# A change to a kernel

A Trainium2 kernel in raw Bass. Each change is traced through the code before it is run; then its result is given, and at the end why.

## The inputs

From the reference program:

~~~python
kernel_name = 'mk_conv_attn_hybrid_d2_conv_nchw256_r4_d4c63b'
~~~

The reference program's inputs, by name, type and shape:

~~~text
x: float32 [4, 64, 16, 16]
L0_conv_proj1_w: float32 [64, 64]
L0_conv_proj1_b: float32 [64]
L0_conv_conv0_w: float32 [64, 1, 5, 5]
L0_conv_conv0_b: float32 [64]
L0_conv_inproj_w: float32 [64, 64]
L0_conv_inproj_b: float32 [64]
L0_conv_dw_w: float32 [64, 1, 3, 3]
L0_conv_dw_b: float32 [64]
L0_conv_ln_g: float32 [64]
L0_conv_ln_b: float32 [64]
L0_conv_off_w: float32 [64, 144]
L0_conv_off_b: float32 [144]
L0_conv_mask_w: float32 [64, 72]
L0_conv_mask_b: float32 [72]
L0_conv_outproj_w: float32 [64, 64]
L0_conv_outproj_b: float32 [64]
L0_conv_conv_w: float32 [64, 64]
L0_conv_conv_b: float32 [64]
L0_conv_proj2_w: float32 [64, 64]
L0_conv_proj2_b: float32 [64]
L1_attn_att_w: float32 [192]
L1_attn_z_w: float32 [64, 128]
L1_attn_z_b: float32 [64]
L1_attn_r_w: float32 [64, 128]
L1_attn_r_b: float32 [64]
L1_attn_f_w: float32 [64, 128]
L1_attn_f_b: float32 [64]
L1_ffn_router_w: float32 [8, 64]
L1_ffn_w1: float32 [8, 64, 64]
L1_ffn_b1: float32 [8, 64]
L1_ffn_w2: float32 [8, 64, 64]
L1_ffn_b2: float32 [8, 64]
~~~

## The kernel

This version passes the check below. Parts that the changes do not touch are left out, as marked.

~~~python
from contextlib import ExitStack
import concourse.bass as bass
from concourse import mybir
ALU = mybir.AluOpType
ACT = mybir.ActivationFunctionType
AX_X = mybir.AxisListType.X
F32 = mybir.dt.float32
BF16 = mybir.dt.bfloat16
I32 = mybir.dt.int32
P = 128
B, C, H, W = 4, 64, 16, 16
BL = 2
BH = B // BL
HW = H * W
N = BL * HW
IT = HW // P
G, GC, K3 = 8, 8, 3
NPT = K3 * K3
XL = 4
XQ = W // XL
XG = XL * G
VW = XL * C
OM = 3 * G * NPT
E = 8
EP = E // 2
K5 = 5
UP, HP = W + 4, W + 2
VP = W + 4
# ... lines 29 to 35 stand in the diff
QB = 4
PARTS = 3
FIELDS = [
    ("proj1", P), ("w5", 25), ("w3", 9), ("b_proj1", 1), ("b_conv0", 1), ("b_dw", 1), ("g_ln", 1), ("b_ln", 1),
    ("eps", 1), ("one", 1), ("minus_one", 1), ("b_proj2", 1), ("b_outproj", 1), ("b_conv", 1), ("wb", 1), ("wc", 1),
    ("b_z", 1), ("b_r", 1), ("b_f", 1), ("b1", EP), ("later", 2), ("ident2", C),
    ("ident", P), ("wa", BH), ("center", P), ("mean", P),
    ("inproj", C), ("offmask", OM), ("b_row", C + OM),
    ("outproj_t", P), ("conv", P), ("proj2", P), ("proj2_t", P),
    ("zx", P), ("za", P), ("rx", P), ("ra", P), ("fx", P), ("fa", P),
    ("w1", EP * BH * P), ("w2", EP * C), ("router", BH * E), ("b2", C), ("pick", EP * P), ("rank", E),
    ("base", 2 * NPT * XL), ("grid", W),
]
COL = {}
# ... lines 50 to 55 left out
def conv_attn_moe(nc, A_x, A_w, v_dram, out):
    ctx = ExitStack()
    with ctx:
        def sb(name, shape, dt=F32):
            return ctx.enter_context(nc.sbuf_tensor(name, shape, dt))
        def sem(name):
            return ctx.enter_context(nc.semaphore(name))
        wts = sb("wts", [P, NCOL])
        def w(name, a=0, b=None, p0=0, p1=P):
            at, width = COL[name]
            return wts[p0:p1, at + a:at + (width if b is None else b)]
# ... lines 67 to 71 left out
        ident4 = sb("ident4", [P, TILE])
        center4 = sb("center4", [P, 2, C])
# ... lines 74 to 85 left out
        upad = sb("upad", [P, BL, UP, UP])
        acc5 = sb("acc5", [P, BL, HW])
        hpad = sb("hpad", [P, BL, HP, HP])
        h_dense = sb("h_dense", [P, BL, HW])
        acc3 = sb("acc3", [P, BL, HW])
        sq = sb("sq", [P, BL, HW])
        lnv = sb("lnv", [P, BL, HW])
        rstd = sb("rstd", [P, BL, HW])
        xn = sb("xn", [P, BL, HW])
        x1 = sb("x1", [P, BL, HW])
        v_tok = sb("v_tok", [P, BL, VW])
        v_win = sb("v_win", [P, BL, K5, VWX * C])
# ... lines 98 to 103 left out
        hat = sb("hat", [P, BL, K3, 2, NPT * XG])
# ... lines 105 to 107 left out
        ym = sb("ym", [P, BL, K3, NPT * XG])
        terms = sb("terms", [P, BL, K3, K3, NPT * XG])
        diag_room = terms[:, :, :, :, :].rearrange("p b x y c -> p (b x y c)")
        diag5 = diag_room[:, 0:PE5 * TILE].rearrange("p (k n) -> p k n", k=PE5)
        diag3 = diag_room[:, PE5 * TILE:(PE5 + PE3) * TILE].rearrange("p (k n) -> p k n", k=PE3)
        prod = sb("prod", [P, BL, K5, K5, VW])
        tap_room = prod[:, :, :, :, :].rearrange("p b y x c -> p b (y x c)")
        by_tap5 = tap_room[:, :, 0:TG * HW].rearrange("p b (r n) -> p b r n", r=TG)
        by_tap3 = tap_room[:, :, TG * HW:2 * TG * HW].rearrange("p b (r n) -> p b r n", r=TG)
# ... lines 117 to 124 left out
        s_v = sb("s_v", [P, W * C])
# ... lines 126 to 189 left out
        both = sb("both", [P, BL, NT, E])
# ... lines 191 to 198 left out
        ps = ctx.enter_context(nc.psum_tensor("ps", [P, BL * QB, 512], F32))
        def bank(bl, i):
            return ps[:, bl * QB + i, :]
# ... lines 202 to 207 left out
        diag5_set = sem("diag5_set")
        ident4_set = sem("ident4_set")
        center4_cleared = sem("center4_cleared")
        center4_set = sem("center4_set")
        diag3_set = sem("diag3_set")
        cenh_set = sem("cenh_set")
        half_set = sem("half_set")
        pick_set = sem("pick_set")
        b2_step = sem("b2_step")
# ... lines 217 to 223 stand in the diff
        out5_act = sem("out5_act")
        out5_dve = sem("out5_dve")
        out3_act = sem("out3_act")
        out3_dve = sem("out3_dve")
        xb_ready = sem("xb_ready")
        conv5_done = sem("conv5_done")
        h_ready = sem("h_ready")
        h_copied = sem("h_copied")
        combos_done = sem("combos_done")
        combos_copied = sem("combos_copied")
        d1_done = sem("d1_done")
        v_done = sem("v_done")
        v_copied = sem("v_copied")
        sq1_done = sem("sq1_done")
        var1_done = sem("var1_done")
        ln1_done = sem("ln1_done")
        rstd1_done = sem("rstd1_done")
        xn_done = sem("xn_done")
# ... lines 242 to 324 left out
        rall_step = [sem(f"rall_step{bl}") for bl in range(BL)]
        route_step = [sem(f"route_step{bl}") for bl in range(BL)]
        v_stored = [sem(f"v_stored{bl}") for bl in range(BL)]
        v_windowed = [sem(f"v_windowed{bl}") for bl in range(BL)]
        slow_loaded = [sem(f"slow_loaded{bl}") for bl in range(BL)]
        def grid(ap):
            return ap.rearrange("p (y x) -> p y x", y=H)
        def tokens(tile, bl, bh, xl):
            p0, p1_ = half(bh)
# ... lines 334 to 341 stand in the diff
            return ps[:, bl * QB + 2:bl * QB + 4, :].rearrange("p b (k c) -> p (b k) c", k=2)
        def off_ps(bl):
            return om_ps(bl)[:, :, 0:2 * NPT * G].rearrange("p x (q g) -> p q x g", g=G)
        def msk_ps(bl):
            return om_ps(bl)[:, :, 2 * NPT * G:OM].rearrange("p x (q g) -> p q x g", g=G)
        def points(ap):
            return ap.rearrange("p (q x g) -> p q x g", x=XL, g=G)
        def a5_rows(bl, first, last):
            i, at = (0, first) if first < AR else (1, first - AR)
            return bank(bl, i)[:, at * K5 * XG:(at + last - first) * K5 * XG].rearrange(
                "p (y x c) -> p y x c", x=K5, c=XG)
        block = ctx.enter_context(nc.Block())
        @block.sync
        def _(sp):
# ... lines 356 to 362 left out
            for bl in range(BL):
                sp.wait_ge(v_copied, bl + 1)
                for bh in range(BH):
                    p0, p1_ = half(bh)
                    inside = v_dram[BL * bh + bl, 2:2 + H, 2:2 + W, :].rearrange("y (q x) c -> y q (x c)", q=XQ)
                    sp.dma_start(inside, v_tok[p0:p1_, bl, :]).then_inc(v_stored[bl], 16)
                sp.wait_ge(v_stored[bl], 16 * BH)
                for dy in range(K5):
                    for bh in range(BH):
                        p0, p1_ = half(bh)
                        rows = bass.AP(v_dram.tensor, v_dram[BL * bh + bl, dy].offset,
                                       [[VP * C, H], [VW, XQ], [1, VWX * C]])
                        sp.dma_start(v_win[p0:p1_, bl, dy, :], rows).then_inc(v_windowed[bl], 16)
# ... lines 376 to 380 left out
        def _(pool):
            g = nc.gpsimd
            g.memset(upad[:, :, :, :], 0.0).then_inc(pads_zero, 1)
            g.memset(ones[:, :], 1.0).then_inc(ones_set, 1)
            g.memset(hpad[:, :, :, :], 0.0).then_inc(pads_zero, 1)
            g.memset(zeros[:, :], 0.0).then_inc(zeros_set, 1)
            g.memset(center4[:, :, :], -1.0 / C).then_inc(center4_cleared, 1)
# ... lines 388 to 390 left out
            g.tensor_tensor(diag3[:, :, :], ident4[:, :].unsqueeze(1).broadcast_to([P, PE3, TILE]),
                            w("w3", 0, PE3).unsqueeze(2).broadcast_to([P, PE3, TILE]), ALU.mult).then_inc(diag3_set, 1)
            pool.wait_ge(center4_cleared, 1)
            blocks = center4[:, :, :].rearrange("p i c -> p (i c)")
            own = bass.AP(blocks.tensor, blocks.offset, [list(blocks.ap[0]), [C + TILE, 2], [1, TILE]])
            g.tensor_scalar(own, ident4[:, :].unsqueeze(1).broadcast_to([P, 2, TILE]), -1.0 / C, None,
                            ALU.add).then_inc(center4_set, 1)
            for i, name in enumerate(("b_r", "b_f")):
                g.tensor_scalar(half_rf[:, i:i + 1], w(name), 0.5, None, ALU.mult).then_inc(half_set, 1)
            g.tensor_scalar(cenh[:, :], w("center"), 0.5, None, ALU.mult).then_inc(cenh_set, 1)
            g.tensor_scalar(xb[:, :, :], x_in[:, :, :], w("b_proj2"), None, ALU.add).then_inc(xb_ready, 1)
# ... lines 402 to 413 left out
            def side_terms(bl):
                pool.wait_ge(ym_done, bl + 1)
                pool.wait_ge(hats_done, 2 * bl + 2)
                g.tensor_tensor(terms[:, bl, K3 - 1, :, :], ym[:, bl, :, :],
                                hat[:, bl, K3 - 1, 0, :].unsqueeze(1).broadcast_to([P, K3, NPT * XG]),
                                ALU.mult).then_inc(side_terms_done, 1)
            def merge(bl):
                for dy in range(MERGED[bl]):
                    pool.wait_ge(prod_done, K5 * bl + dy + 1)
                    into = prod[:, bl, dy, 0:2, :]
                    g.tensor_tensor(into, into, prod[:, bl, dy, 3:5, :], ALU.add).then_inc(merge_done, 1)
            for bl in range(BL):
                side_terms(bl)
            for bl in range(BL):
# ... lines 428 to 430 left out
                with pool.If(is_far > 0):
# ... lines 432 to 438 left out
                    g.tensor_tensor(points(pos), points(pos), base, ALU.add)
                    pool.drain()
                    g0 = COL["grid"][0]
                    def hats(dst, axis, coordinate):
                        at = wts[:, bass.ds(g0 + coordinate, 1)].broadcast_to([P, NPT * XG])
                        g.tensor_tensor(dst, s_pos[:, bl, axis, :], at, ALU.subtract)
                        pool.drain()
                        g.tensor_scalar(s_min[:, :], dst, 0.0, None, ALU.min)
                        pool.drain()
                        g.tensor_scalar(dst, dst, 0.0, None, ALU.max)
                        pool.drain()
                        g.tensor_tensor(dst, s_min[:, :], dst, ALU.subtract)
                        pool.drain()
                        g.tensor_scalar(dst, dst, 1.0, 0.0, ALU.add, ALU.max)
                        pool.drain()
                    with pool.Fori(0, H) as y:
                        for bh in range(BH):
                            p0, p1_ = half(bh)
                            row = v_dram[BL * bh + bl].rearrange("y x c -> y (x c)")[bass.ds(y + 2, 1),
                                                                                      2 * C:(2 + W) * C]
                            pool.dma_start(s_v[p0:p1_, :], row.broadcast_to([64, W * C])).then_inc(slow_loaded[bl], 16)
                        hats(s_hy[:, :], 1, y)
                        pool.wait_ge(slow_loaded[bl], 16 * BH * (y + 1))
                        g.tensor_tensor(s_hy[:, :], s_hy[:, :], prob[:, bl, :], ALU.mult)
                        pool.drain()
                        with pool.Fori(0, W) as x:
                            hats(s_hx[:, :], 0, x)
                            g.tensor_tensor(s_hx[:, :], s_hx[:, :], s_hy[:, :], ALU.mult)
                            pool.drain()
                            for a, b, n in ((0, 4, 4), (0, 2, 2), (0, 1, 1), (0, 8, 1)):
                                into = s_hx[:, a * XG:(a + n) * XG]
                                g.tensor_tensor(into, into, s_hx[:, b * XG:(b + n) * XG], ALU.add)
                                pool.drain()
                            g.tensor_tensor(
# ... lines 473 to 476 left out
                                .broadcast_to([P, XL, G, GC]), ALU.mult)
                            pool.drain()
                            g.tensor_tensor(s_out[:, :], s_out[:, :], s_term[:, :], ALU.add)
                            pool.drain()
                    g.tensor_tensor(samp[:, bl, :].rearrange("p (x c) -> p x c", c=GC),
                                    s_out[:, :].rearrange("p (x c) -> p x c", c=GC),
                                    rsum[:, bl, :].unsqueeze(2).broadcast_to([P, XG, GC]), ALU.mult)
                    pool.drain()
                g.memset(slow_mark[:, bl:bl + 1], 0.0).then_inc(slow_done, 1)
            for bl in range(BL):
                pool.wait_ge(x2_done, bl + 1)
                pool.wait_ge(t2_done, bl + 1)
                g.tensor_tensor(base_out[:, bl, :], t2[:, bl, :], x2[:, bl, :], ALU.add).then_inc(base_done, 1)
            for bl in range(BL):
# ... lines 491 to 493 left out
                for step in range(3):
                    if step:
                        pool.wait_ge(rall_step[bl], step)
                    to = rall[:, bl, :].unsqueeze(2) if n == 1 else rsums[:, bl, :, 0:n]
                    g.tensor_tensor(to, left[:, :, 0:n], left[:, :, n:2 * n], ALU.add).then_inc(
# ... lines 499 to 502 left out
        def _(act):
            a = nc.scalar
            LN_EXP = "natural_log_exp_and_others"
            act.dma_start(wts[:, CUTS[0]:CUTS[1]], A_w[:, CUTS[0]:CUTS[1]]).then_inc(w_loaded[0], 16)
            for i in (2, 4):
                act.dma_start(wts[:, CUTS[i]:CUTS[i + 1]], A_w[:, CUTS[i]:CUTS[i + 1]]).then_inc(w_loaded[i], 16)
            a.preload_act_table(ACT.Gelu)
            act.wait_ge(w_loaded[0], 16)
            act.wait_ge(pads_zero, 1)
            for bl in range(BL):
                act.wait_ge(proj1_done, bl + 1)
# ... lines 514 to 541 stand in the diff
                a.activation(x1[:, bl, :], xn[:, bl, :], ACT.Gelu, bias=w("b_ln"),
                             scale=w("g_ln")).then_inc(x1_done, 1)
            a.preload_act_table_set(LN_EXP)
            def hats(bl):
                act.wait_ge(off_done, bl + 1)
                a.activation(lg[:, bl, :, :].rearrange("p q (x g) -> p q x g", g=G), msk_ps(bl),
                             ACT.Copy).then_inc(lg_copied, 1)
                a.activation(points(o_abs[:, bl, :]), off_ps(bl), ACT.Abs).then_inc(abs_done, 1)
                def far_hats(axis, done):
                    off = off_ps(bl)[:, axis * NPT:(axis + 1) * NPT]
                    a.activation(points(hat[:, bl, 2, axis, :]), off, ACT.Relu).then_inc(done, 1)
                    a.activation(points(hat[:, bl, 0, axis, :]), off, ACT.Relu, scale=-1.0).then_inc(done, 1)
                far_hats(1, hats_y_done)
                if bl:
                    act.wait_ge(abs_done, bl + 1)
                    a.activation(hat[:, bl, 1, :, :].rearrange("p c n -> p (c n)"), o_abs[:, bl, :], ACT.Identity,
                                 bias=w("one"), scale=-1.0).then_inc(near_hat[bl], 1)
# ... lines 559 to 564 left out
            def over(bl):
                act.wait_ge(abs_done, bl + 1)
                a.activation(s_pos[:, bl, :, :].rearrange("p c n -> p (c n)"), o_abs[:, bl, :], ACT.Relu,
                             bias=w("minus_one"), accum_out=over_sum[:, bl:bl + 1]).then_inc(over_done, 1)
            def samples(bl):
                act.wait_ge(sT_done, bl + 1)
                a.activation(samp_t[:, bl, :].rearrange("p (q x) -> p x q", x=XL),
                             bank(bl, 0)[:, 0:HW].rearrange("p (x q) -> p x q", x=XL), ACT.Copy).then_inc(sT_copied, 1)
            def copy_tokens(bl):
                act.wait_ge(xtok_done, bl + 1)
                both_it = bank(bl, 2).rearrange("p (t c) -> p t c", t=IT)
                a.activation(a_col[:, bl, :, :], both_it[:, :, P:P + BH], ACT.Copy).then_inc(acol_copied, 1)
                a.activation(xh_tok[:, bl, :, :], both_it[:, :, 0:P], ACT.Copy).then_inc(xtok_copied, 1)
            def softmax_exp(bl):
                act.wait_ge(nbias_done, bl + 1)
                for bh in range(BH):
                    for it in range(IT):
                        a.activation(pr[:, bl, bh * IT + it, :], bank(bl, bh)[:, it * HW:(it + 1) * HW], ACT.Exp,
                                     bias=nbias[:, bl, it, bh:bh + 1],
                                     accum_out=prsum[:, bl, it, bh:bh + 1]).then_inc(exp_done, 1)
            def copy_turned(bl):
                act.wait_ge(pT_done, 2 * bl + 1)
                a.activation(prT[:, bl, 0, :], bank(bl, 0), ACT.Copy).then_inc(pT_copied_act, 1)
            def copy_att(bl):
                act.wait_ge(att_done, bl + 1)
                a.activation(att[:, bl, :], bank(bl, 2)[:, HW:2 * HW], ACT.Copy).then_inc(att_copied, 1)
            def gates(bl):
                act.wait_ge(gates_done, 2 * bl + 1)
                a.activation(rt[:, bl, :], bank(bl, 3)[:, HW:2 * HW], ACT.Tanh, bias=half_rf[:, 0:1],
                             scale=0.5).then_inc(r_done, 1)
                a.activation(zt[:, bl, :], bank(bl, 3)[:, 0:HW], ACT.Tanh, bias=w("b_z")).then_inc(z_done, 1)
                act.wait_ge(gates_done, 2 * bl + 2)
                a.activation(ft[:, bl, :], bank(bl, 2)[:, 0:HW], ACT.Tanh, bias=half_rf[:, 1:2],
# ... lines 598 to 604 left out
            square(0, bank(0, 3)[:, 0:HW], sq2, t0_done, sq2_done)
            inverse_std(0, lnv2, rstd2, var2_done, ln2_done, rstd2_done)
            square(1, bank(1, 3)[:, 0:HW], sq2, t0_done, sq2_done)
            inverse_std(1, lnv2, rstd2, var2_done, ln2_done, rstd2_done)
# ... lines 609 to 620 left out
            square(0, bank(0, 0)[:, 0:HW], sq3, d3_done, sq3_done)
            a.preload_act_table_set(LN_EXP)
            square(1, bank(1, 0)[:, 0:HW], sq3, d3_done, sq3_done)
            for bl in range(BL):
                inverse_std(bl, lnv3, rstd3, var3_done, ln3_done, rstd3_done)
# ... lines 626 to 629 left out
            for ep in range(EP):
                for bl in range(BL):
                    act.wait_ge(hid_done, ep * BL + bl + 1)
                    a.activation(h_act[:, bl, ep, :], hid_bank(bl, ep), ACT.Gelu,
                                 bias=w("b1", ep, ep + 1)).then_inc(gelu_done, 1)
        @block.vector
        def _(dve):
            v = nc.vector
            v.memset(idle[:, :], 0.0).then_inc(idle_set, 1)
            dve.wait_ge(w_loaded[0], 16)
            v.tensor_tensor(ident4[:, :], w("ident2", 0, TILE), w("ident2", TILE, C), ALU.add).then_inc(ident4_set, 1)
# ... lines 641 to 653 stand in the diff
                    if i:
                        dve.wait_ge(b_row_step, 2 * i)
                    v.tensor_copy(b_row_part[:, i, :], left).then_inc(b_row_step, 1)
                    dve.wait_ge(b_row_step, 2 * i + 1)
                    v.scalar_tensor_tensor(out=b_row_rest[:, i, :], in0=b_row_part[:, i, :],
                                           scalar=w("later", i, i + 1, 0, PARTS), in1=left, op0=ALU.mult,
                                           op1=ALU.add).then_inc(b_row_step, 1)
# ... lines 661 to 687 stand in the diff
                v.tensor_tensor(b_oc[:, :], bank(0, 3)[:, P:P + 1], w("b_conv"), ALU.add)
                v.tensor_copy(w2c[:, :], bank(0, 3)[:, 2 * P:3 * P]).then_inc(combos_copied, 1)
            normed1(0)
            copy_combos()
            normed1(1)
            for bl in range(BL):
                dve.wait_ge(v_done, bl + 1)
                v.tensor_copy(v_tok[:, bl, :], bank(bl, 0)[:, 0:VW]).then_inc(v_copied, 1)
            def softmax(bl):
# ... lines 697 to 703 left out
                if bl == 0:
                    dve.wait_ge(abs_done, bl + 1)
                    v.tensor_scalar(hat[:, bl, 1, :, :].rearrange("p c n -> p (c n)"), o_abs[:, bl, :], -1.0, 1.0,
                                    ALU.mult, ALU.add).then_inc(near_hat[bl], 1)
            def masked_hats(bl):
# ... lines 709 to 711 left out
                v.tensor_tensor(ym[:, bl, :, :], hat[:, bl, :, 1, :],
                                prob[:, bl, :].unsqueeze(1).broadcast_to([P, K3, NPT * XG]),
                                ALU.mult).then_inc(ym_done, 1)
            def window_terms(bl, jx):
# ... lines 716 to 718 left out
                v.tensor_tensor(terms[:, bl, jx, :, :], ym[:, bl, :, :],
                                hat[:, bl, jx, 0, :].unsqueeze(1).broadcast_to([P, K3, NPT * XG]),
                                ALU.mult).then_inc(terms_done, 1)
            def mask_sums(bl):
                v.tensor_reduce(psum_p[:, bl, :], prob[:, bl, :].rearrange("p (q x) -> p x q", q=NPT), AX_X,
                                ALU.add).then_inc(psum_done, 1)
# ... lines 725 to 727 left out
            def products(bl, dy):
                if dy == 0:
                    dve.wait_ge(v_windowed[bl], 16 * BH * K5)
                    dve.wait_ge(a5_done, bl + 1)
                row = v_win[:, bl, dy, 0:VW]
                win = bass.AP(row.tensor, row.offset, [list(row.ap[0]), [C, K5], [GC, XG], [1, GC]])
                v.tensor_tensor(prod[:, bl, dy, :, :].rearrange("p d (x c) -> p d x c", c=GC), win,
                                a5_rows(bl, dy, dy + 1)[:, 0].unsqueeze(3).broadcast_to([P, K5, XG, GC]),
                                ALU.mult).then_inc(prod_done, 1)
            def merge_last():
                dve.wait_ge(prod_done, K5 * BL)
                into = prod[:, 1, K5 - 1, 0:2, :]
                v.tensor_tensor(into, into, prod[:, 1, K5 - 1, 3:5, :], ALU.add).then_inc(last_merged, 1)
# ... lines 741 to 743 left out
            def normalise(bl):
                dve.wait_ge(sum_done, bl + 1)
                dve.wait_ge(rsum_done, 1)
                v.tensor_tensor(samp[:, bl, :].rearrange("p (x c) -> p x c", c=GC),
                                bank(bl, 2)[:, 0:VW].rearrange("p (x c) -> p x c", c=GC),
                                rsum[:, bl, :].unsqueeze(2).broadcast_to([P, XG, GC]), ALU.mult).then_inc(samp_done, 1)
            def gate_u(bl):
                dve.wait_ge(attn0_done, bl + 1)
                dve.wait_ge(u_ready, bl + 1)
                dve.wait_ge(combos_copied, 1)
                v.scalar_tensor_tensor(out=grid(zu[:, bl, :]), in0=grid(bank(bl, 2)[:, 0:HW]), scalar=b_oc[:, 0:1],
                                       in1=upad[:, bl, 2:2 + H, 2:2 + W], op0=ALU.add,
                                       op1=ALU.mult).then_inc(zu_done, 1)
            def copy_t0(bl):
                dve.wait_ge(t0_done, bl + 1)
                dve.wait_ge(xb_ready, 1)
                v.tensor_tensor(t0[:, bl, :], bank(bl, 0)[:, 0:HW], xb[:, bl, :], ALU.add).then_inc(t0_copied, 1)
            def normed2(bl):
                dve.wait_ge(rstd2_done, bl + 1)
                v.tensor_tensor(xh[:, bl, :], bank(bl, 3)[:, 0:HW], rstd2[:, bl, :], ALU.mult).then_inc(xh_done, 1)
                dve.wait_ge(xh_done, bl + 1)
                v.tensor_scalar(q[:, bl, :], xh[:, bl, :], w("wc"), w("wb"), ALU.mult, ALU.add).then_inc(q_done, 1)
            def score_max(bl):
# ... lines 767 to 772 left out
                v.tensor_tensor(a_max[:, bl, :, :], smax[:, bl, :, :], a_col[:, bl, :, :],
                                ALU.add).then_inc(amax_done, 1)
# ... lines 775 to 777 left out
            def t0_xh(bl):
                dve.wait_ge(t0_copied, bl + 1)
                dve.wait_ge(xh_done, bl + 1)
                v.scalar_tensor_tensor(out=t0h[:, bl, :], in0=xh[:, bl, :], scalar=0.5, in1=t0[:, bl, :], op0=ALU.mult,
                                       op1=ALU.add).then_inc(t0h_done, 1)
            def inverse_rows(bl):
                for bh in range(BH):
# ... lines 785 to 787 left out
                    for it in range(IT):
                        v.tensor_scalar(norm[:, bl, bh * IT + it, :], w("ident"), prinv[:, bl, it, bh:bh + 1], None,
                                        ALU.mult).then_inc(norm_done, 1)
# ... lines 791 to 793 left out
            def gated(bl):
                dve.wait_ge(r_done, bl + 1)
                v.scalar_tensor_tensor(out=rx_[:, bl, :], in0=rt[:, bl, :], scalar=0.5, in1=xh[:, bl, :], op0=ALU.mult,
                                       op1=ALU.mult).then_inc(rx_done, 1)
                dve.wait_ge(rx_done, bl + 1)
                dve.wait_ge(t0h_done, bl + 1)
                v.tensor_tensor(gsum[:, bl, :], rx_[:, bl, :], t0h[:, bl, :], ALU.add).then_inc(gsum_done, 1)
                dve.wait_ge(z_done, bl + 1)
                dve.wait_ge(f_done, bl + 1)
                v.scalar_tensor_tensor(out=fz_[:, bl, :], in0=ft[:, bl, :], scalar=1.0, in1=zt[:, bl, :], op0=ALU.add,
                                       op1=ALU.mult).then_inc(fz_done, 1)
                dve.wait_ge(fz_done, bl + 1)
                dve.wait_ge(gsum_done, bl + 1)
                v.scalar_tensor_tensor(out=t2[:, bl, :], in0=fz_[:, bl, :], scalar=0.5, in1=gsum[:, bl, :],
                                       op0=ALU.mult, op1=ALU.add).then_inc(t2_done, 1)
            def normed3(bl):
                dve.wait_ge(rstd3_done, bl + 1)
                v.tensor_tensor(x2[:, bl, :], bank(bl, 0)[:, 0:HW], rstd3[:, bl, :], ALU.mult).then_inc(x2_done, 1)
# ... lines 812 to 854 left out
            def routed(build, *outside):
                for bl in range(BL):
                    for signal in outside:
                        dve.wait_ge(signal, bl + 1)
                    if steps[0]:
                        dve.wait_ge(route_step[bl], steps[0])
                    build(bl).then_inc(route_step[bl], 1)
                steps[0] += 1
# ... lines 863 to 866 left out
            steps = [0]
# ... lines 868 to 872 left out
            routed(lambda b: v.scalar_tensor_tensor(out=r1[:, b, :, :], in0=rsub[:, b, :, :], scalar=0.0, in1=rank,
                                                    op0=ALU.is_equal, op1=ALU.mult), rsub_done)
            routed(lambda b: v.tensor_reduce(k1[:, b, :], r1[:, b, :, :], AX_X, ALU.max))
            routed(lambda b: v.tensor_tensor(p1[:, b, :, :], rank, over_e(k1, b), ALU.is_equal))
            routed(lambda b: v.scalar_tensor_tensor(out=rest[:, b, :, :], in0=p1[:, b, :, :], scalar=-1e30,
                                                    in1=rsub[:, b, :, :], op0=ALU.mult, op1=ALU.add))
            routed(lambda b: v.tensor_reduce(m2[:, b, :], rest[:, b, :, :], AX_X, ALU.max))
            routed(lambda b: v.tensor_tensor(e2[:, b, :, :], rest[:, b, :, :], over_e(m2, b), ALU.is_equal))
            routed(lambda b: v.tensor_tensor(r2[:, b, :, :], e2[:, b, :, :], rank, ALU.mult))
            routed(lambda b: v.tensor_reduce(k2[:, b, :], r2[:, b, :, :], AX_X, ALU.max))
            routed(lambda b: v.tensor_tensor(p2[:, b, :, :], rank, over_e(k2, b), ALU.is_equal))
            routed(lambda b: v.tensor_tensor(both[:, b, :, :], p1[:, b, :, :], p2[:, b, :, :], ALU.add))
            routed(lambda b: v.tensor_tensor(csel[:, b, :, :], both[:, b, :, :], rexp[:, b, :, :], ALU.mult),
                   rexp_done)
            routed(lambda b: v.tensor_reduce(tot[:, b, :], csel[:, b, :, :], AX_X, ALU.add))
            routed(lambda b: v.scalar_tensor_tensor(out=guard[:, b, :], in0=rall[:, b, :], scalar=1e-12,
                                                    in1=tot[:, b, :], op0=ALU.mult, op1=ALU.max), rall_done)
            routed(lambda b: v.reciprocal(tinv[:, b, :], guard[:, b, :]))
            routed(lambda b: v.tensor_tensor(comb[:, b, :, :], csel[:, b, :, :], over_e(tinv, b), ALU.mult))
# ... lines 892 to 895 left out
            for bl in range(BL):
                dve.wait_ge(route_step[bl], steps[0])
# ... lines 898 to 903 left out
            for ep in range(EP):
                for bl in range(BL):
# ... lines 906 to 910 left out
                    v.tensor_tensor(h_cmb[:, bl, ep % 2, :], h_act[:, bl, ep, :], bank(bl, 2),
                                    ALU.mult).then_inc(hcmb_done, 1)
            for bl in range(BL):
                dve.wait_ge(y_done, (EP - 1) * BL + bl + 1)
                dve.wait_ge(base_done, bl + 1)
                v.tensor_tensor(res[:, bl, :], bank(bl, 3)[:, 0:HW], base_out[:, bl, :], ALU.add).then_inc(res_done, 1)
        @block.tensor
        def _(pe):
            def mm(out_, lhsT, rhs, start=True, stop=True):
                return nc.tensor.matmul(out_, lhsT, rhs, start=start, stop=stop, skip_group_check=True)
            def keep_warm(n, into):
                for _ in range(n):
                    mm(into, idle[:, 0:P], idle[:, :])
            pe.wait_ge(idle_set, 1)
            keep_warm(WARM["projection"], bank(1, 3))
            pe.wait_ge(x_loaded, 16)
            pe.wait_ge(w_loaded[0], 16)
# ... lines 928 to 988 stand in the diff
            mm(bank(0, 3)[:, P:P + 1], w("conv"), w("b_outproj"))
            mm(bank(0, 3)[:, 2 * P:3 * P], w("proj2_t"), w("center")).then_inc(combos_done, 1)
            keep_warm(WARM["v"], bank(1, 0))
            pe.wait_ge(w_loaded[2], 16)
            pe.wait_ge(ones_set, 1)
            pe.wait_ge(b_row_step, 2 * PARTS - 1)
            for bl in range(BL):
                pe.wait_ge(h_copied, bl + 1)
                mm(bank(bl, 0)[:, 0:VW].rearrange("p (x c) -> p x c", c=C), ones[:, :],
                   b_row[:, 0:C].unsqueeze(1).broadcast_to([PARTS, XL, C]), True, False)
                for xl in range(XL):
                    for bh in range(BH):
                        p0, p1_ = half(bh)
                        last = mm(bank(bl, 0)[p0:p1_, xl * C:(xl + 1) * C], tokens(h_dense, bl, bh, xl),
                                  w("inproj", p0=p0, p1=p1_), False, True)
                last.then_inc(v_done, 1)
# ... lines 1005 to 1010 left out
            for bl in range(BL):
                if bl:
                    keep_warm(WARM["offsets1"], bank(0, 0))
                pe.wait_ge(x1_done, bl + 1)
                for xl in range(XL):
                    for bh in range(BH):
                        p0, p1_ = half(bh)
                        last = mm(om_ps(bl)[p0:p1_, xl, 0:OM], tokens(x1, bl, bh, xl), w("offmask", p0=p0, p1=p1_),
                                  False, True)
# ... lines 1020 to 1026 stand in the diff
                        pe.wait_ge(terms_done, (K3 - 1) * bl + 2 - jx)
                    else:
                        pe.wait_ge(side_terms_done, bl + 1)
                    for jy in range(K3):
                        term = terms[:, bl, jx, jy, :].rearrange("p (i j c) -> p j i c", i=K3, j=K3)
                        cut = AR - jy
                        last = mm(a5_rows(bl, jy, AR)[:, :, jx:jx + K3, :], w("ident"), term[:, 0:cut],
                                  jx == order[0] and jy == 0, jx == order[-1] and jy == K3 - 1)
                        if jy:
                            last = mm(a5_rows(bl, AR, AR + jy)[:, :, jx:jx + K3, :], w("ident"), term[:, cut:K3],
                                      jx == order[0] and jy == 1,
                                      jx == order[-1] and jy == K3 - 1)
                last.then_inc(a5_done, 1)
# ... lines 1040 to 1043 left out
            def window_sum(bl, dy):
                if dy == 0:
                    pe.wait_ge(far_set, bl + 1)
                pe.wait_ge(prod_done, K5 * bl + dy + 1)
                for dx in (2, 0, 1):
# ... lines 1049 to 1053 left out
                    last = mm(bank(bl, 2)[:, 0:VW], w("ident"), prod[:, bl, dy, dx, :],
                              dy == 0 and dx == 2, dy == K5 - 1 and dx == 1)
                if dy == K5 - 1:
                    last.then_inc(sum_done, 1)
            def to_channels(bl):
                pe.wait_ge(samp_done, bl + 1)
                pe.wait_ge(slow_done, bl + 1)
                for xl in range(XL):
                    for bh in range(BH):
                        p0, p1_ = half(bh)
                        last = mm(bank(bl, 0)[p0:p1_, xl * 64:xl * 64 + 64], samp[p0:p1_, bl, xl * C:(xl + 1) * C],
                                  w("ident2", p0=p0, p1=p1_))
                last.then_inc(sT_done, 1)
            def shortcut(bl):
                pe.wait_ge(xb_ready, 1)
                mm(bank(bl, 3)[:, 0:HW], w("center"), xb[:, bl, :], True, False)
# ... lines 1070 to 1076 left out
            def variance(bl, tile, ready, done):
                pe.wait_ge(ready, bl + 1)
                mm(bank(bl, 1)[:, 0:HW], w("mean"), tile[:, bl, :]).then_inc(done, 1)
            def scores(bl, it):
# ... lines 1081 to 1083 left out
                for m in range(2):
                    for bh in range(BH):
                        p0, p1_ = half(bh)
                        o0, o1 = half(m)
                        c0 = it * P + m * 64
                        last = mm(bank(bl, bh)[o0:o1, it * HW:(it + 1) * HW], q[p0:p1_, bl, c0:c0 + 64],
                                  xh[p0:p1_, bl, :])
                if it == IT - 1:
                    last.then_inc(scores_done, 1)
            def token_major(bl):
                pe.wait_ge(xh_done, bl + 1)
                at = COL["ident"][0]
                for it in range(IT):
                    last = mm(bank(bl, 2)[:, it * HW:it * HW + P + BH], xh[:, bl, it * P:(it + 1) * P],
                              wts[:, at:at + P + BH])
                last.then_inc(xtok_done, 1)
            def turn(bl):
                for bh in range(BH):
                    pe.wait_ge(norm_done, BH * IT * bl + IT * (bh + 1))
                    for it in range(IT):
                        for jt in range(IT):
                            c0 = jt * HW + it * P
                            last = mm(bank(bl, bh)[:, c0:c0 + P], pr[:, bl, bh * IT + it, jt * P:(jt + 1) * P],
                                      norm[:, bl, bh * IT + it, :])
                    last.then_inc(pT_done, 1)
            def attend(bl):
                pe.wait_ge(pT_copied_act, bl + 1)
                pe.wait_ge(pT_copied_dve, bl + 1)
                for jt in range(IT):
                    for bh in range(BH):
                        p0, p1_ = half(bh)
                        last = mm(bank(bl, 2)[p0:p1_, HW:2 * HW], xh_tok[:, bl, jt, p0:p1_],
                                  prT[:, bl, bh, jt * HW:(jt + 1) * HW], False, jt == IT - 1)
                last.then_inc(att_done, 1)
# ... lines 1118 to 1127 left out
            def centre3(bl):
                pe.wait_ge(cenh_set, 1)
                pe.wait_ge(gsum_done, bl + 1)
                mm(bank(bl, 0)[:, 0:HW], w("center"), gsum[:, bl, :], True, False)
# ... lines 1132 to 1134 left out
            keep_warm(WARM["weights"], bank(1, 0))
# ... lines 1136 to 1141 left out
            for dy in range(K5):
# ... lines 1143 to 1175 left out
            def route(bl):
                pe.wait_ge(x2_done, bl + 1)
                for it in range(IT):
                    last = mm(bank(bl, 2)[:, it * BH * E:(it + 1) * BH * E], x2[:, bl, it * P:(it + 1) * P], w("router"))
                last.then_inc(route_done, 1)
            def hidden(ep, bl):
                if ep == 3:
                    pe.wait_ge(gelu_done, bl + 1)
                for bh in range(BH):
                    at = (ep * BH + bh) * P
                    last = mm(hid_bank(bl, ep)[:, bh * HW:(bh + 1) * HW], w("w1", at, at + P), x2[:, bl, :])
                last.then_inc(hid_done, 1)
            def turn_comb(bl):
# ... lines 1189 to 1191 left out
                for bh in range(BH):
                    for it in range(IT):
                        c0 = bh * HW + it * P
                        last = nc.tensor.transpose(
                            turned[0:PARTS * E, c0:c0 + P],
                            cparts[:, bl, it * BH + bh, :, :].rearrange("p a e -> p (a e)"), ident_b[:, :])
                last.then_inc(combT_done, 1)
            def bias2(bl):
                pe.wait_ge(b2_step, 2 * PARTS - 1)
                for i in range(PARTS):
                    for bh in range(BH):
                        p0, p1_ = half(bh)
                        mm(bank(bl, 3)[p0:p1_, 0:HW], b2_parts[:, i, :], comb_t[:, bl, bh * HW:(bh + 1) * HW],
# ... lines 1205 to 1223 left out
            for ep in range(EP):
                for bl in range(BL):
# ... lines 1226 to 1232 left out
                    for bh in range(BH):
                        p0, p1_ = half(bh)
                        last = mm(bank(bl, 3)[p0:p1_, 0:HW], w("w2", ep * C, (ep + 1) * C),
                                  h_cmb[:, bl, ep % 2, bh * HW:(bh + 1) * HW], ep == 0, ep == EP - 1)
                    last.then_inc(y_done, 1)
def _packed(i):
# ... lines 1239 to 1241 left out
    def diag(a):
# ... lines 1243 to 1258 left out
    f["proj1"] = diag(g[L0 + "proj1_w"])
    f["w5"] = both(g[L0 + "conv0_w"].reshape(C, 25))
    f["w3"] = both(g[L0 + "dw_w"].reshape(C, 9))
    for name, key in (("b_proj1", "proj1_b"), ("b_conv0", "conv0_b"), ("b_dw", "dw_b"), ("g_ln", "ln_g"),
                      ("b_ln", "ln_b"), ("b_proj2", "proj2_b"), ("b_outproj", "outproj_b"), ("b_conv", "conv_b")):
        f[name] = both(g[L0 + key][:, None])
    f["eps"] = np.full((P, 1), 1e-5, np.float32)
# ... lines 1266 to 1270 left out
    for gate in "zrf":
        f["b_" + gate] = both(g[L1 + gate + "_b"][:, None])
        f[gate + "x"] = diag(g[L1 + gate + "_w"][:, :C].T)
        f[gate + "a"] = diag(g[L1 + gate + "_w"][:, C:].T)
# ... lines 1275 to 1279 left out
    f["center"] = diag((np.eye(C) - 1.0 / C).astype(np.float32))
    f["mean"] = diag(np.full((C, C), 1.0 / C, np.float32))
# ... lines 1282 to 1289 left out
    f["outproj_t"] = diag(g[L0 + "outproj_w"].T)
    f["conv"] = diag(g[L0 + "conv_w"])
    f["proj2"] = diag(g[L0 + "proj2_w"])
    f["proj2_t"] = diag(g[L0 + "proj2_w"].T)
    w1 = np.zeros((BH, C, EP, BH, 2, C), np.float32)
    for bh in range(BH):
# ... lines 1296 to 1305 left out
    base = np.zeros((P, 2, K3, K3, XL), np.float32)
    base[:, 0] = ((p % XQ) * XL)[:, None, None, None] + np.arange(XL) + (np.arange(K3) - 1)[:, None, None]
    base[:, 1] = ((p // XQ) % H)[:, None, None, None] + (np.arange(K3) - 1)[None, :, None]
    f["rank"] = np.tile(E - np.arange(E, dtype=np.float32), (P, 1))
    f["base"] = base.reshape(P, -1)
    f["grid"] = np.tile(np.arange(W, dtype=np.float32), (P, 1))
# ... lines 1312 to 1314 left out
def kernel(**inputs):
# ... lines 1316 to 1331 left out
    return np.ascontiguousarray(got.reshape(2, C, BL, H, W).transpose(0, 2, 1, 3, 4).reshape(B, C, H, W))
~~~

## The check

Each version is built for the chip and then run in the instruction-level simulator with its race detector on. The run must end, and the outputs must be finite and agree with the reference within bounds. A version can fail by a data race, a semaphore race, a deadlock, NaN or inf, wrong values, a read of memory that it has not written, or a refusal by the build. The simulator fills memory that was never written with NaN and refuses most reads of bytes that still belong to an earlier tile.

## Change 1, to the kernel above

~~~diff
--- before.py
+++ after.py
@@ -29,7 +29,7 @@
 VWX = XL + 4
 TILE = 32
 TG = P // TILE
-PE5, PE3 = 24, 8
+PE5, PE3 = 20, 8
 AR = 3
 MERGED = 5, 4
 WARM = {"projection": 8, "conv5": 2, "v": 1, "offsets": 1, "offsets1": 1, "weights": 10, "close_l0": 2, "route": 4}
@@ -217,7 +217,7 @@
         b_row_step = sem("b_row_step")
         proj1_done = sem("proj1_done")
         u_ready = sem("u_ready")
-        acc5_done = sem("acc5_done")
+        acc5_step = sem("acc5_step")
         acc3_done = sem("acc3_done")
         taps5_done = sem("taps5_done")
         taps3_done = sem("taps3_done")
@@ -334,8 +334,23 @@
             return tile[p0:p1_, bl, xl:HW:XL]
         def row_group(r):
             return r * TILE, r * TILE + TILE
-        def tap_banks(bl, first, last):
-            return ps[:, bl * QB + first:bl * QB + last, 0:HW]
+        def tap5_out(r, t):
+            o0, o1 = row_group(t)
+            return ps[o0:o1, r, :].rearrange("p (b y x) -> p b y x", b=BL, y=H)
+        def tap3_out(bl, r, t):
+            o0, o1 = row_group(t)
+            return grid(ps[o0:o1, QB * (1 - bl) + r, 0:HW])
+        def tap5_banks(bl, first, last):
+            return ps[:, first:last, bl * HW:(bl + 1) * HW]
+        def tap3_banks(bl, first, last):
+            at = QB * (1 - bl)
+            return ps[:, at + first:at + last, 0:HW]
+        def h_ps(bl):
+            return ps[:, (QB, 0)[bl], (HW, 0)[bl]:(HW, 0)[bl] + HW]
+        def d1_ps(bl):
+            return bank(1 - bl, 1)[:, 0:HW]
+        def var1_ps(bl):
+            return bank(1 - bl, 1)[:, HW:2 * HW]
         def hid_bank(bl, ep):
             return bank(bl, (0, 1, 3, 0)[ep])
         def om_ps(bl):
@@ -514,28 +529,28 @@
                 a.activation(upad[:, bl, 2:2 + H, 2:2 + W], grid(bank(bl, 0)[:, 0:HW]), ACT.Gelu,
                              bias=w("b_proj1")).then_inc(u_ready, 1)
             a.preload_act_table_set(LN_EXP)
-            def copy_taps(bl, dst, ready, done):
-                act.wait_ge(ready, bl + 1)
-                a.activation(dst[:, bl, 0:TG // 2, :], tap_banks(bl, 0, TG // 2), ACT.Copy).then_inc(done, 1)
-            for bl in range(BL):
-                copy_taps(bl, by_tap5, taps5_done, out5_act)
+            act.wait_ge(taps5_done, 1)
+            for bl in range(BL):
+                a.activation(by_tap5[:, bl, 0:TG // 2, :], tap5_banks(bl, 0, TG // 2), ACT.Copy).then_inc(out5_act, 1)
             for bl in range(BL):
                 act.wait_ge(h_ready, bl + 1)
                 a.activation(grid(h_dense[:, bl, :]), hpad[:, bl, 1:1 + H, 1:1 + W], ACT.Copy).then_inc(h_copied, 1)
-                copy_taps(bl, by_tap3, taps3_done, out3_act)
+            for bl in range(BL):
+                act.wait_ge(taps3_done, bl + 1)
+                a.activation(by_tap3[:, bl, 0:TG // 2, :], tap3_banks(bl, 0, TG // 2), ACT.Copy).then_inc(out3_act, 1)
             def square(bl, src, dst, ready, done):
                 act.wait_ge(ready, bl + 1)
                 a.activation(dst[:, bl, :], src, ACT.Square).then_inc(done, 1)
-            def inverse_std(bl, log, dst, ready, between, done):
+            def inverse_std(bl, log, dst, ready, between, done, src=None):
                 act.wait_ge(ready, bl + 1)
-                at = HW if between is ln1_done else 0
-                a.activation(log[:, bl, :], bank(bl, 1)[:, at:at + HW], ACT.Ln, bias=w("eps")).then_inc(between, 1)
+                a.activation(log[:, bl, :], bank(bl, 1)[:, 0:HW] if src is None else src, ACT.Ln,
+                             bias=w("eps")).then_inc(between, 1)
                 act.wait_ge(between, bl + 1)
                 a.activation(dst[:, bl, :], log[:, bl, :], ACT.Exp, scale=-0.5).then_inc(done, 1)
             for bl in range(BL):
-                square(bl, bank(bl, 1)[:, 0:HW], sq, d1_done, sq1_done)
-            for bl in range(BL):
-                inverse_std(bl, lnv, rstd, var1_done, ln1_done, rstd1_done)
+                square(bl, d1_ps(bl), sq, d1_done, sq1_done)
+            for bl in range(BL):
+                inverse_std(bl, lnv, rstd, var1_done, ln1_done, rstd1_done, var1_ps(bl))
             a.preload_act_table(ACT.Gelu)
             for bl in range(BL):
                 act.wait_ge(xn_done, bl + 1)
@@ -641,13 +656,16 @@
             dve.wait_ge(ident4_set, 1)
             v.tensor_tensor(diag5[:, :, :], ident4[:, :].unsqueeze(1).broadcast_to([P, PE5, TILE]),
                             w("w5", 0, PE5).unsqueeze(2).broadcast_to([P, PE5, TILE]), ALU.mult).then_inc(diag5_set, 1)
-            def last_tap(bl, k, side, acc, padded, weights, bias, ready, done):
-                dve.wait_ge(ready, bl + 1)
-                v.tensor_scalar(grid(acc[:, bl, :]), padded[:, bl, k // side:k // side + H, k % side:k % side + W],
-                                w(weights, k, k + 1), w(bias), ALU.mult, ALU.add).then_inc(done, 1)
-            def copy_taps(bl, dst, ready, done):
-                dve.wait_ge(ready, bl + 1)
-                v.tensor_copy(dst[:, bl, TG // 2:TG, :], tap_banks(bl, TG // 2, TG)).then_inc(done, 1)
+            def taps(bl, first, side, acc, padded, weights, bias, step):
+                for n, k in enumerate(range(first, side * side)):
+                    src = padded[:, bl, k // side:k // side + H, k % side:k % side + W]
+                    if n == 0:
+                        v.tensor_scalar(grid(acc[:, bl, :]), src, w(weights, k, k + 1), w(bias), ALU.mult,
+                                        ALU.add).then_inc(step, 1)
+                    else:
+                        dve.wait_ge(step, bl * (side * side - first) + n)
+                        v.scalar_tensor_tensor(out=grid(acc[:, bl, :]), in0=src, scalar=w(weights, k, k + 1),
+                                               in1=grid(acc[:, bl, :]), op0=ALU.mult, op1=ALU.add).then_inc(step, 1)
             def bias_row():
                 left = w("b_row", p1=PARTS)
                 for i in range(PARTS - 1):
@@ -661,27 +679,32 @@
                     left = b_row_rest[:, i, :]
                 dve.wait_ge(b_row_step, 2 * PARTS - 2)
                 v.tensor_copy(b_row[:, :], left).then_inc(b_row_step, 1)
-            def add_tap(bl):
+            def add_taps(bl):
                 dve.wait_ge(conv5_done, bl + 1)
-                dve.wait_ge(acc5_done, bl + 1)
-                v.tensor_tensor(hpad[:, bl, 1:1 + H, 1:1 + W], grid(bank(bl, 1)[:, 0:HW]), grid(acc5[:, bl, :]),
+                dve.wait_ge(acc5_step, (bl + 1) * (K5 * K5 - PE5))
+                v.tensor_tensor(hpad[:, bl, 1:1 + H, 1:1 + W], grid(h_ps(bl)), grid(acc5[:, bl, :]),
                                 ALU.add).then_inc(h_ready, 1)
-                last_tap(bl, PE3, 3, acc3, hpad, "w3", "b_dw", h_ready, acc3_done)
-            for bl in range(BL):
-                last_tap(bl, PE5, 5, acc5, upad, "w5", "b_conv0", u_ready, acc5_done)
+            for bl in range(BL):
+                dve.wait_ge(u_ready, bl + 1)
+                taps(bl, PE5, K5, acc5, upad, "w5", "b_conv0", acc5_step)
             dve.wait_ge(pads_zero, 2)
-            copy_taps(0, by_tap5, taps5_done, out5_dve)
-            add_tap(0)
-            copy_taps(1, by_tap5, taps5_done, out5_dve)
-            copy_taps(0, by_tap3, taps3_done, out3_dve)
-            add_tap(1)
-            copy_taps(1, by_tap3, taps3_done, out3_dve)
+            dve.wait_ge(taps5_done, 1)
+            for bl in range(BL):
+                v.tensor_copy(by_tap5[:, bl, TG // 2:TG, :], tap5_banks(bl, TG // 2, TG)).then_inc(out5_dve, 1)
+            for bl in range(BL):
+                add_taps(bl)
+            for bl in range(BL):
+                dve.wait_ge(h_ready, bl + 1)
+                taps(bl, PE3, K3, acc3, hpad, "w3", "b_dw", acc3_done)
+            for bl in range(BL):
+                dve.wait_ge(taps3_done, bl + 1)
+                v.tensor_copy(by_tap3[:, bl, TG // 2:TG, :], tap3_banks(bl, TG // 2, TG)).then_inc(out3_dve, 1)
             dve.wait_ge(w_loaded[1], 16)
             dve.wait_ge(w_loaded[2], 16)
             bias_row()
             def normed1(bl):
                 dve.wait_ge(rstd1_done, bl + 1)
-                v.tensor_tensor(xn[:, bl, :], bank(bl, 1)[:, 0:HW], rstd[:, bl, :], ALU.mult).then_inc(xn_done, 1)
+                v.tensor_tensor(xn[:, bl, :], d1_ps(bl), rstd[:, bl, :], ALU.mult).then_inc(xn_done, 1)
             def copy_combos():
                 dve.wait_ge(combos_done, 1)
                 v.tensor_copy(w_oc[:, :], bank(0, 3)[:, 0:P])
@@ -928,61 +951,60 @@
             for bl in range(BL):
                 mm(bank(bl, 0)[:, 0:HW], w("proj1"), x_in[:, bl, :]).then_inc(proj1_done, 1)
             keep_warm(WARM["conv5"], bank(1, 3))
-            def tap_round(bl, step, count, side, padded, diag):
-                for r in range(TG):
-                    p0, p1_ = row_group(r)
-                    for t in range(TG):
-                        k = step * TG + t
-                        o0, o1 = row_group(t)
-                        last = mm(grid(bank(bl, r)[o0:o1, 0:HW]), diag[p0:p1_, k, :],
-                                  padded[p0:p1_, bl, k // side:k // side + H, k % side:k % side + W],
-                                  step == 0, step == count // TG - 1)
-                return last
-            def conv5(bl, first, last):
-                for step in range(first, last):
-                    done = tap_round(bl, step, PE5, 5, upad, diag5)
-                return done
+            def conv5():
+                for step in range(PE5 // TG):
+                    for r in range(TG):
+                        p0, p1_ = row_group(r)
+                        for t in range(TG):
+                            k = step * TG + t
+                            last = mm(tap5_out(r, t), diag5[p0:p1_, k, :],
+                                      upad[p0:p1_, :, k // K5:k // K5 + H, k % K5:k % K5 + W],
+                                      step == 0, step == PE5 // TG - 1)
+                last.then_inc(taps5_done, 1)
             def sum_taps5(bl):
                 pe.wait_ge(out5_act, bl + 1)
                 pe.wait_ge(out5_dve, bl + 1)
                 for r in range(TG):
                     o0, o1 = row_group(r)
-                    last = mm(bank(bl, 1)[o0:o1, 0:HW], ident4[:, :], by_tap5[:, bl, r, :])
+                    last = mm(h_ps(bl)[o0:o1, :], ident4[:, :], by_tap5[:, bl, r, :])
                 last.then_inc(conv5_done, 1)
             def conv3(bl):
                 pe.wait_ge(h_ready, bl + 1)
                 for step in range(PE3 // TG):
-                    done = tap_round(bl, step, PE3, 3, hpad, diag3)
-                done.then_inc(taps3_done, 1)
+                    for r in range(TG):
+                        p0, p1_ = row_group(r)
+                        for t in range(TG):
+                            k = step * TG + t
+                            last = mm(tap3_out(bl, r, t), diag3[p0:p1_, k, :],
+                                      hpad[p0:p1_, bl, k // K3:k // K3 + H, k % K3:k % K3 + W],
+                                      step == 0, step == PE3 // TG - 1)
+                last.then_inc(taps3_done, 1)
             def sum_taps3(bl):
                 pe.wait_ge(center4_set, 1)
+                pe.wait_ge(acc3_done, bl + 1)
+                mm(d1_ps(bl), w("center"), acc3[:, bl, :], True, False)
                 pe.wait_ge(out3_act, bl + 1)
                 pe.wait_ge(out3_dve, bl + 1)
                 for part in range(2):
                     for bh in range(BH):
                         o0, o1 = half(bh)
-                        mm(bank(bl, 1)[o0:o1, 0:HW], center4[:, part, :],
-                           by_tap3[:, bl, 2 * bh + part, :], part == 0, False)
-                pe.wait_ge(acc3_done, bl + 1)
-                mm(bank(bl, 1)[:, 0:HW], w("center"), acc3[:, bl, :], False, True).then_inc(d1_done, 1)
-            steps = PE5 // TG
+                        last = mm(d1_ps(bl)[o0:o1, :], center4[:, part, :], by_tap3[:, bl, 2 * bh + part, :],
+                                  False, part == 1)
+                last.then_inc(d1_done, 1)
             pe.wait_ge(diag5_set, 1)
-            pe.wait_ge(u_ready, 1)
-            conv5(0, 0, steps).then_inc(taps5_done, 1)
             pe.wait_ge(u_ready, 2)
-            conv5(1, 0, steps // 2 + 1)
+            conv5()
             sum_taps5(0)
-            conv5(1, steps // 2 + 1, steps).then_inc(taps5_done, 1)
+            sum_taps5(1)
             pe.wait_ge(w_loaded[1], 16)
             pe.wait_ge(diag3_set, 1)
             conv3(0)
-            sum_taps5(1)
+            conv3(1)
             sum_taps3(0)
-            conv3(1)
             sum_taps3(1)
             for bl in range(BL):
                 pe.wait_ge(sq1_done, bl + 1)
-                mm(bank(bl, 1)[:, HW:2 * HW], w("mean"), sq[:, bl, :]).then_inc(var1_done, 1)
+                mm(var1_ps(bl), w("mean"), sq[:, bl, :]).then_inc(var1_done, 1)
             pe.wait_ge(w_loaded[1], 16)
             pe.wait_ge(w_loaded[3], 16)
             mm(bank(0, 3)[:, 0:P], w("outproj_t"), w("conv"))
@@ -1020,7 +1042,7 @@
                 last.then_inc(off_done, 1)
             def window_weights(bl):
                 pe.wait_ge(v_copied, bl + 1)
-                pe.wait_ge(xn_done, bl + 1)
+                pe.wait_ge(xn_done, BL)
                 order = (1, 2, 0)
                 for jx in order:
                     if jx < K3 - 1:
~~~

### Trace

**Step 1. The diff, hunk by hunk.**
- Constants: `PE5` goes from 24 to 20, so `diag5` covers 20 taps and `diag3` starts at column 640 of `diag_room`.
- Semaphores: `acc5_done` becomes `acc5_step`.
- Helpers: new PSUM views `tap5_out`, `tap3_out`, `tap5_banks`, `tap3_banks`, `h_ps`, `d1_ps`, `var1_ps`.
- ScalarE: the tap5 copies wait once on `taps5_done`. Both `h_dense` copies come before both tap3 copies. `square` and `inverse_std` read the new views.
- VectorE: `taps` loops over five 5x5 taps and one 3x3 tap. `add_taps` reads `h_ps`. The order of copies, adds and taps changes.
- `normed1` reads `d1_ps`.
- TensorE: `conv5` runs once for both images, then both sums, both `conv3`, both `sum_taps3`. In `sum_taps3` the centre matmul moves to the front.
- `window_weights` waits for `xn_done` at `BL`.

**Step 2. Addresses of the new views** (`ps` index = bl*4 + i, 512 fp32 each).
- `tap5_out(r, t)`: bank r (0..3), partitions 32t..32t+31, all 512 columns.
- `tap3_out(0, r, t)`: bank 4+r, columns 0:256. `tap3_out(1, r, t)`: bank r, columns 0:256.
- `h_ps(0)`: bank 4, columns 256:512. `h_ps(1)`: bank 0, columns 0:256.
- `d1_ps(0)`: `bank(1, 1)` = bank 5, columns 0:256. `d1_ps(1)`: bank 1, columns 0:256.
- `var1_ps(0)`: bank 5, columns 256:512. `var1_ps(1)`: bank 1, columns 256:512.

**Step 3. Is `conv5` legal, and are its banks free?** The moving operand is [32, 2, 16, 16], 512 columns, and the output is one full bank, which is the limit. Step runs 0..4. The first trip has k = 0..3 with start set; the last has k = 16..19 with stop set. Row tile r always writes bank r, so different row tiles never share a bank. Each t has its own quadrant, so a start clears only that quadrant's bits. Bank 0 held `proj1` of image 0, which ScalarE read before `u_ready`. `pe.wait_ge(u_ready, 2)` closes it. `keep_warm` uses bank 7, outside the range.

**Step 4. The tap5 copies and sums.** ScalarE reads banks 0 and 1, VectorE banks 2 and 3, both after `taps5_done` 1, so they never share a bank. `sum_taps5(0)` waits for `out5_act` 1 and `out5_dve` 1 and writes bank 4, whose old `proj1` half was read before `u_ready` 2. ScalarE may still be reading banks 0 and 1 for image 1, a different bank. `sum_taps5(1)` writes bank 0 after `out5_act` 2, when both ScalarE reads of bank 0 are complete. No overlap remains there.

**Step 5. The `acc5` chain counts.** `side*side - first` is 5. For image 0, n = 0 increments to 1, n = 1 waits for 1, n = 4 waits for 4, and the end value is 5. For image 1, n = 1 waits for 6, n = 4 for 9, and the end is 10. `add_taps` waits for 5 and 10. One engine makes all the increments. Each read of `acc5` follows a wait on its writer, which the Trainium skill demands even on one VectorE queue. For 3x3, first is 8, so only n = 0 runs and `acc3_done` reaches 1 then 2, as its waits expect. The weights k = 20..24 lie inside `w5`, 25 wide.

**Step 6. Does `conv3` overwrite anything unread?** `conv3(0)` fills banks 4..7. Bank 4 also holds `h_ps(0)`, read by `add_taps(0)`, whose increment is `h_ready` 1. `pe.wait_ge(h_ready, bl + 1)` orders the two. `conv3(1)` fills banks 0..3. `h_ps(1)` in bank 0 is read before `h_ready` 2, and the tap5 reads ended before `out5_act` 2 and `out5_dve` 2, both of which TensorE has waited for. Sound.

**Step 7. Does the centre matmul at the front of `sum_taps3` wait for the readers of its bank?** The new order is:
`pe.wait_ge(acc3_done, bl + 1)`
`mm(d1_ps(bl), w("center"), acc3[:, bl, :], True, False)`
`pe.wait_ge(out3_act, bl + 1)`

For image 0 the matmul writes bank 5, columns 0:256, all 128 partitions. Those bytes are `tap3_out(0, 1, t)`, the partial taps of row group 1. Their reader is ScalarE: `a.activation(by_tap3[:, bl, 0:TG // 2, :], tap3_banks(bl, 0, TG // 2), ACT.Copy)`, where `tap3_banks(0, 0, 2)` is `ps[:, 4:6, 0:256]`, banks 4 and 5. The increment that marks this read complete is `out3_act`, and TensorE waits for it only after the matmul.

Could some earlier wait imply it? Before this matmul TensorE has waited for `h_ready` 1 and 2 (VectorE), `acc3_done` 1 (VectorE), `center4_set` and `diag3_set` (GpSimd), `w_loaded[1]`, and `out5_act` 2 (ScalarE, but earlier in its stream than the tap3 copy). VectorE's `acc3_done` follows `h_ready` and not any ScalarE tap3 copy. Nothing carries the completion of the ScalarE read to TensorE.

On the other side, ScalarE waits for `h_ready` 1 and makes an `h_dense` copy, waits for `h_ready` 2 and makes the second, waits for `taps3_done` 1 and reads. Meanwhile TensorE runs the 32 matmuls of `conv3(1)` and then writes. Nothing says which comes first.

**Step 8. The same place for image 1.** `d1_ps(1)` is bank 1, columns 0:256, which is `tap3_out(1, 1, t)`. ScalarE reads banks 0 and 1 for its second copy after `taps3_done` 2. When `sum_taps3(1)` starts, TensorE has waited for `out3_act` 1 only. After `acc3_done` 2 it writes bank 1 straight away, so the gap is nearly certain to be hit: the second ScalarE copy starts only after the first has ended, about when TensorE is released. Besides the lost taps, the Trainium skill's page on PSUM states that a TensorE write beside a ScalarE read of one bank and quadrant raises a collision error, with wrong data for the reader.

**Step 9. The remaining places.**
- Accumulation in `d1_ps`: the centre matmul starts over all four quadrants, and the `center4` matmuls add with start False. The flags are consistent.
- `var1_ps` writes the other half of the bank after `sq1_done`, and its start clears bits only; the `d1` data stays.
- `normed1` reads `d1_ps` after `rstd1_done`.
- `a5_rows(0, ...)` covers banks 0 and 1. Bank 1 now belongs to image 1's `d1`, and `pe.wait_ge(xn_done, BL)` covers that crossing.
- The combos in bank 3 come after `out3_dve` 2, so VectorE's read of bank 3 is over.
- No wait forms a cycle: ScalarE's wait for `h_ready` 2 needs only `out5_act`, already issued, and `add_taps`, which does not wait for ScalarE's later copies.

**Step 10. Weighing.** Build rules, counts and the earlier bank reuse hold up. The fault is the centre matmul into bank 5 (and bank 1) ahead of `out3_act`, while ScalarE's read of those very bytes is unordered. Wrong values could follow if the write lands first, but the missing order exists on every schedule, and a race detector meets it at that write or read. The forecast is a data race on PSUM.

Verdict before the run: it fails with a data race (chance of passing: 3 in 100).

### Result

The version failed with a data race.

~~~text
PsumBankConflict: PSUM bank conflict (core 0): PE WRITE(ps) and the earlier Activation READ(ps) both use PSUM bank 5, partitions 0-31, and nothing orders them: the earlier instruction is Activation instruction #10 and engine PE is only synchronized with Activation instructions through #7.
Prior Instruction I-403 : ACT Activation wait:S[taps3_done]>=1 out=[dt.float32@prod_set+1024:[[12800, 128], [1, 512]]] in=[dt.float32@ps_set+2048:[[4096, 128], [512, 2], [1, 256]], 0, 1, 0] func=ActivationFunctionType.Copy  update:S[out3_act]++1
Current Instruction I-1063 :  PE Matmult wait:S[acc3_done]>=1 out=[dt.float32@ps_set+2560:[[4096, 128], [1, 256]]] in=[dt.float32@acc3_set:[[512, 128], [1, 256]], dt.float32@wts_set+378:[[4442, 128], [1, 128]]] start_tensor_calc=True stop_tensor_calc=False tile_size=(128, 128) tile_position=(0, 0) 
~~~

## Trying a fix

Step 7 found this. Activation #10 is the image 0 tap3 copy from `ps_set+2048`, banks 4 and 5; the PE write at `ps_set+2560` is the centre matmul. PE's knowledge ends at #7, the second tap5 copy. Step 8's image 1 case shares the repair.

~~~diff
--- before.py
+++ after.py
@@ -983,6 +983,6 @@
                 pe.wait_ge(center4_set, 1)
                 pe.wait_ge(acc3_done, bl + 1)
+                pe.wait_ge(out3_act, bl + 1)
                 mm(d1_ps(bl), w("center"), acc3[:, bl, :], True, False)
-                pe.wait_ge(out3_act, bl + 1)
                 pe.wait_ge(out3_dve, bl + 1)
                 for part in range(2):
~~~

`out3_act` at `bl + 1` now orders ScalarE's read of bank 5 or bank 1 before the centre matmul. VectorE reads banks 2, 3, 6 and 7, so `out3_dve` may stay behind it. The count is unchanged, and the ScalarE copy needs only `h_ready` 2 and `taps3_done`, both reached earlier, so no cycle forms. The centre matmul still opens the accumulation. Remaining risk: a hidden conflict in left-out lines that use the moved banks. Chance of passing: 90 in 100.

The patched version passed the check.

The run confirms that the wait on `out3_act` before the centre matmul ends the reported race, and no second fault showed; the patched version was not run on a chip. The patch cures the fault for both images, since `bl` covers bank 5 and bank 1. The matmul keeps its place at the head of the sum, before `out3_dve`.

## Why change 1 failed

The deciding rule is the Trainium skill's on PSUM: two engines in one bank and quadrant must be kept apart by semaphores. Before the change the centre matmul came last, and both `out3` waits stood ahead of the sum's first write to the bank. On a chip, an overlap raises a collision and spoils the copied taps; a write that lands first replaces them. How often either occurs was not run.

The trace in hindsight. The forecast was right. Step 7 decided it, with the bank, the columns and the missing wait on `out3_act`. Step 8 goes too far in "the second ScalarE copy starts only after the first has ended": back-to-back ACTIVATEs are measured on trn2 to overlap by about 93 ns. Between `out3_act` 1 and the write to bank 1 TensorE also waits for `out3_dve` 1 and issues the four `center4` matmuls of image 0, so "nearly certain to be hit" is not shown. Its finding for image 1 stands in the code, bank 1 with only `out3_act` 1 awaited, but the message shows only image 0; the patched version orders both.

To carry over. When a change moves a matmul ahead of waits, or maps its output onto a bank that held partial results, check that each engine's copy out of that bank is still ordered, by a wait on it or by a chain of waits, before the next write to the same bank and quadrant.
